# A change to a kernel

A Trainium2 kernel in raw Bass. Each change is traced through the code before it is run; then its result is given, and at the end why.

## The inputs

From the reference program:

~~~python
kernel_name = 'mk_xattn_seq_d2_seqx_r4_954af4'
~~~

The reference program's inputs, by name, type and shape:

~~~text
x: float32 [16, 256, 512]
ctx_2048: float32 [16, 256, 512]
mask_1x1xSxS2_fc1: float32 [1, 1, 256, 256]
mask_Bx1xSxS2_ff1: float32 [16, 1, 256, 256]
L0_xattn_ln1_s: float32 [512]
L0_xattn_ln1_b: float32 [512]
L0_xattn_w_qkv: float32 [512, 1536]
L0_xattn_b_qkv: float32 [1536]
L0_xattn_w_ao: float32 [512, 512]
L0_xattn_b_ao: float32 [512]
L0_xattn_ln2_s: float32 [512]
L0_xattn_ln2_b: float32 [512]
L0_xattn_w_q: float32 [512, 512]
L0_xattn_b_q: float32 [512]
L0_xattn_w_kv: float32 [512, 1024]
L0_xattn_b_kv: float32 [1024]
L0_xattn_w_co: float32 [512, 512]
L0_xattn_b_co: float32 [512]
L0_xattn_ln3_s: float32 [512]
L0_xattn_ln3_b: float32 [512]
L0_xattn_w1: float32 [512, 2048]
L0_xattn_b1: float32 [2048]
L0_xattn_w2: float32 [2048, 512]
L0_xattn_b2: float32 [512]
L1_xattn_ln1_w: float32 [512]
L1_xattn_ln1_b: float32 [512]
L1_xattn_ln2_w: float32 [512]
L1_xattn_ln2_b: float32 [512]
L1_xattn_maa_x: float32 [512]
L1_xattn_maa_w: float32 [512]
L1_xattn_maa_k: float32 [512]
L1_xattn_maa_v: float32 [512]
L1_xattn_maa_r: float32 [512]
L1_xattn_maa_g: float32 [512]
L1_xattn_maa_w1: float32 [512, 160]
L1_xattn_maa_w2: float32 [5, 32, 512]
L1_xattn_time_decay: float32 [512]
L1_xattn_decay_w1: float32 [512, 64]
L1_xattn_decay_w2: float32 [64, 512]
L1_xattn_faaaa: float32 [32, 16, 1]
L1_xattn_Wr: float32 [512, 512]
L1_xattn_Wk: float32 [512, 512]
L1_xattn_Wv: float32 [512, 512]
L1_xattn_Wg: float32 [512, 512]
L1_xattn_Wo: float32 [512, 512]
L1_xattn_gn_w: float32 [512]
L1_xattn_gn_b: float32 [512]
L1_xattn_fmaa_k: float32 [512]
L1_xattn_fmaa_r: float32 [512]
L1_xattn_fWk: float32 [512, 512]
L1_xattn_fWr: float32 [512, 512]
L1_xattn_fWv: float32 [512, 512]
~~~

## The kernel

This version passes the check below. Parts that the changes do not touch are left out, as marked.

~~~python
from contextlib import ExitStack
import numpy as np
from concourse import mybir
F32 = mybir.dt.float32
F32R = mybir.dt.float32r
ALU = mybir.AluOpType
ACT = mybir.ActivationFunctionType
AX = mybir.AxisListType.X
P = 128
B, T, C = 16, 256, 512
KC = C // P
TC = T // P
NH, HD = 16, 32
HPC = P // HD
FF = 4 * C
FC = FF // P
RH, RS = 32, 16
DM, NMIX = 32, 5
DD = 64
# ... lines 20 to 32 left out
class Units:
    def __init__(self, uses):
        self.uses = uses
        self.at = {name: i for i, (name, _, _) in enumerate(uses)}
        self.per = {}
        self.order = {}
        for name, _, reader in uses:
            self.per[reader] = self.per.get(reader, 0) + 1
            self.order[name] = self.per[reader]
    def filled(self, it, name):
        return it * len(self.uses) + (self.at[name] + 1)
# ... lines 44 to 61 left out
def layernorm_stats(nc, x, stats, mv, ve):
    for tc in range(TC):
        nc.vector.bn_stats(stats[:, tc, :], x[:, tc, :])
    nc.vector.drain()
    for tc in range(TC):
        nc.vector.bn_aggr(mv[:, tc, :], stats[:, tc, :])
    nc.vector.drain()
    return nc.vector.tensor_scalar(ve[:, :], mv[:, :, 1], EPS, None, ALU.add)
def layernorm_apply(nc, x, mv, rstd, xhat):
    for tc in range(TC):
# ... lines 72 to 77 stand in the diff
    B_Q, B_K, B_V = ("b_q", "b_qx"), ("b_k", "b_kx"), ("b_v", "b_vx")
    SELF, CROSS = 0, 1
    LT = 3
    FILLS = {0: ["q3"], 1: ["k2"], 2: ["k3"], 3: ["ctx2"], 4: ["ctx3", "v0"], 5: ["v1"], 6: ["out0", "encT0"], 7: ["lnT0", "lnT1"], 8: ["encT1"], 9: ["out1", "q0"], 10: ["k0"], 11: ["ctx0", "q1"], 12: ["k1"], 13: ["q2"], 14: ["ctx1"]}
    AT = {"xb": 1, "root": 4, "stats": 4, "apply": 6}
    SPLIT_AT = {"q": (2, 3, 7, 8), "k": (2, 3, 4, 5), "v": (10, 11, 12, 13), "o": (12, 13, 14, 15)}
    PART = {"attn": ("k2", "q3", "k3", "v0", "v1", "ctx0", "ctx1"), "lag": ("ctx2", "ctx3", "out0", "out1"),
            "front": ("encT0", "encT1", "lnT0", "lnT1", "q0", "k0", "q1", "k1", "q2")}
    PART_OF = {name: part for part, names in PART.items() for name in names}
    SHIFT = {"attn": 0, "lag": -1, "front": 1}
    units = Units([(name, i % 4, "act" if name in ("lnT0", "lnT1", "v0", "v1") else "dve")
                   for i, name in enumerate(name for n in range(NH) for name in FILLS.get(n, []))])
    with ExitStack() as ctx:
        def sb(name, *shape, dtype=F32):
            return ctx.enter_context(nc.sbuf_tensor(tag + name, list(shape), dtype))
        def split(name, *shape):
            return sb(name + "_high", *shape, dtype=F32R), sb(name + "_low", *shape, dtype=F32R)
        def sem(name):
            return ctx.enter_context(nc.semaphore(tag + name))
        x_in = w["x_in"]
        xb = sb("xb", P, TC, C)
        lnT = sb("lnT", P, KC, T)
        ln_parts = split("ln", P, KC, T)
        enc = sb("enc", P, TC, C)
        src_parts = (ln_parts, split("enc", P, KC, T))
        parts_qk = sb("parts_qk", P, 2, 4, 2, T, dtype=F32R)
        HIGH, LOW = {"q": 1, "k": 2}, {"q": 0, "k": 3}
        SLOTS = (slice(1, 3), slice(1, 4, 2), slice(0, 3, 2))
# ... lines 106 to 112 stand in the diff
        t = sb("t", P, 2, TC, T)
        prob = sb("prob", P, 4, TC, T)
        probT = sb("probT", P, 2 * HPC, TC, T)
        raw = sb("raw", P, 3, 2, C)
        stage = {"q": prob[:, :, :, :].rearrange("p c s t -> p c (s t)"),
                 "k": probT[:, 0:KC, :, :].rearrange("p c s t -> p c (s t)"),
                 "v": probT[:, KC:2 * KC, :, :].rearrange("p c s t -> p c (s t)"),
                 "o": raw[:, 0:2, :, :].rearrange("p a c n -> p (a c) n")}
        HALVES = [(name, i) for name in "kqvo" for i in range(2)]
# ... lines 122 to 124 left out
        stats = sb("stats", P, TC, 6)
# ... lines 126 to 131 left out
        ps_t = ctx.enter_context(nc.psum_tensor(tag + "ps_t", [P, 2, TC, T], F32))
        row_loaded, x_loaded, xb_loaded = sem("row_loaded"), sem("x_loaded"), sem("xb_loaded")
        enc_loaded, mask_loaded, out_stored = sem("enc_loaded"), sem("mask_loaded"), sem("out_stored")
        mask_released = sem("mask_released")
        filled = sem("filled")
        emptied = {"act": sem("emptied_act"), "dve": sem("emptied_dve")}
        stats_ready, rstd_ready, xhat_ready = sem("stats_ready"), sem("rstd_ready"), sem("xhat_ready")
        xb_ready, out_ready = sem("xb_ready"), sem("out_ready")
        weight_loaded, half_loaded = {n: sem("loaded_" + n) for n in weights}, [sem(f"half_loaded_{i}") for i in range(3)]
        weight_high, weight_split = sem("weight_high"), {n: sem("split_" + n) for n in weights}
        high_ready, ln_split, qk_split = sem("high_ready"), sem("ln_split"), sem("qk_split")
        stacked = [sem(f"stacked_{g}") for g in range(HPC)]
# ... lines 144 to 149 stand in the diff
        weights_d = {"q": ((d["w_qkv"], 0), (d["w_q"], 0)), "k": ((d["w_qkv"], 1), (d["w_kv"], 0)),
                     "v": ((d["w_qkv"], 2), (d["w_kv"], 1)), "o": ((d["w_ao"], 0), (d["w_co"], 0))}
        def head(k, h):
            return k * NH + (h + 1)
        def behind(k, n, lag):
# ... lines 155 to 160 stand in the diff
        QK = [name for name in SPLIT if name[0] in "qk"]
        LATE = len([name for name in QK if PART_OF[name] == "attn"])
        def high_done(k, name):
            return (k + 1) * len(SPLIT) + (SPLIT.index(name) + 1)
        def iterations(engine, body):
            body(-1, {"front": SELF})
            body(0, {"attn": SELF, "front": SELF})
            with engine.Fori(1, B - 1) as k:
                body(k, {"attn": SELF, "lag": SELF, "front": SELF})
            body(B - 1, {"attn": SELF, "lag": SELF, "front": CROSS})
            body(B, {"attn": CROSS, "lag": SELF, "front": CROSS})
            with engine.Fori(B + 1, 2 * B - 1) as k:
                body(k, {"attn": CROSS, "lag": CROSS, "front": CROSS})
            body(2 * B - 1, {"attn": CROSS, "lag": CROSS})
            body(2 * B, {"lag": CROSS})
        def quarter(name, c, phase):
            high, low = [x[:, c, :] for x in weights[name]]
# ... lines 178 to 183 stand in the diff
            return [(name, SPLIT_AT[name].index(n)) for name in names
                    if isinstance(k, int) and k == meet[name] and n in SPLIT_AT[name]]
        with nc.Block() as block:
            @block.sync
            def _(sp):
                def matrix(name, phase):
                    src, third = weights_d[name][phase]
                    return src.rearrange("(c p) n -> p c n", p=P)[:, :, third * C:(third + 1) * C]
                def load_weight(name):
                    sp.dma_start(stage[name], matrix(name, SELF)).then_inc(weight_loaded[name], 16)
                sp.sem_inc(out_stored, 16)
                sp.dma_start(x_in[:, :, :], x_d[0]).then_inc(x_loaded, 16)
                load_weight("q")
                sp.dma_start(w["ident"][:, :], d["ident"]).then_inc(dsem["ident"], 16)
                sp.dma_start(w["cols"][:, :], d["cols"]).then_inc(dsem["cols"], 16)
# ... lines 199 to 205 left out
                def stack_up(split, pair):
                    sp.wait_ge(qk_split, split)
# ... lines 208 to 216 left out
                def second_pair(k):
                    stack_up((k + 1) * 2 * KC, 1)
                def load_x(k, phase, buffer, loaded):
                    if phase == SELF:
                        src = x_d[k]
                    else:
                        sp.wait_ge(out_stored, 16 * (k - B) + 32)
                        src = x2_d[k - B]
                    sp.dma_start(buffer[:, :, :], src).then_inc(loaded, 16)
                def load_front(k, phase):
                    sp.wait_ge(filled, units.filled(k - 1, "lnT1"))
                    load_x(k, phase, x_in, x_loaded)
                    if phase == CROSS:
                        sp.wait_ge(filled, units.filled(k - 1, "encT1"))
                        sp.dma_start(enc[:, :, :], enc_d[k - B]).then_inc(enc_loaded, 16)
# ... lines 232 to 238 left out
                def store(k, phase):
                    sp.wait_ge(out_ready, k + 1)
                    dst = x2_d[k] if phase == SELF else x3_d[k - B]
                    sp.dma_start(dst, xb[:, :, :]).then_inc(out_stored, 16)
                def load_half(name, i):
                    at = HALVES.index((name, i))
                    if at < 3:
                        sp.wait_ge(weight_split["o"], KC)
                    else:
                        before, half = HALVES[at - 3]
                        sp.wait_ge(weight_split[before], KC + 2 * half + 2)
                    sp.dma_start(raw[:, at % 3, :, :], matrix(name, CROSS)[:, 2 * i:2 * i + 2, :]
                                 ).then_inc(half_loaded[at % 3], 16)
# ... lines 252 to 277 left out
                second_pair(B)
# ... lines 279 to 282 left out
                with sp.Fori(B + 1, 2 * B - 1) as k:
                    load_front(k + 1, CROSS)
                    second_pair(k)
                    load_mask(k + 1)
# ... lines 287 to 295 stand in the diff
                sp.wait_ge(out_stored, (2 * B + 1) * 16)
            @block.gpsimd
            def _(pool):
                nc.gpsimd.memset(w["neghalf"][:, :], -0.5)
                nc.gpsimd.drain()
                def split_quarter(name, c, phase):
                    high, low, whole = quarter(name, c, phase)
                    if phase == SELF:
                        pool.wait_ge(weight_loaded[name], 16)
                    else:
                        pool.wait_ge(filled, units.filled(*LAST_USE[name]))
                        at = HALVES.index((name, c // 2))
                        pool.wait_ge(half_loaded[at % 3], 16 * (at // 3) + 16)
                    nc.gpsimd.tensor_copy(high, whole)
                    nc.gpsimd.drain()
                    nc.gpsimd.tensor_tensor(low, whole, high, ALU.subtract).then_inc(weight_split[name], 1)
                def body(k, parts):
                    for n in range(NH):
                        if n == AT["xb"] and "lag" in parts:
                            pool.wait_ge(xb_loaded, 16 * k)
                            nc.gpsimd.tensor_tensor(xb[:, :, :], xb[:, :, :],
                                                    row_out[:, parts["lag"], :].unsqueeze(1).to_broadcast([P, TC, C]),
                                                    ALU.add).then_inc(xb_ready, 1)
                        kk, h = behind(k, n, 1)
                        if ("lag" if n < 1 else "attn") in parts:
                            pool.wait_ge(rsum_ready, head(kk, h))
# ... lines 322 to 328 stand in the diff
                        for name, c in quarters_at(k, n, ("q", "v", "o")):
                            split_quarter(name, c, CROSS)
                    if isinstance(k, int) and k == -1:
# ... lines 332 to 337 left out
            def _(act):
                act.wait_ge(dsem["cols"], 16)
                act.sem_inc(emptied["act"], units.per["act"])
                def high_quarter(name, c, phase):
                    high, low, whole = quarter(name, c, phase)
                    if phase == SELF:
                        act.wait_ge(weight_loaded[name], 16)
                    else:
                        act.wait_ge(filled, units.filled(*LAST_USE[name]))
                        at = HALVES.index((name, c // 2))
                        act.wait_ge(half_loaded[at % 3], 16 * (at // 3) + 16)
                    nc.scalar.copy(high, whole).then_inc(weight_high, 1)
                for c in range(KC):
                    high_quarter("q", c, SELF)
                def move(k, name, phase):
# ... lines 353 to 355 left out
                    if name[:-1] == "encT":
                        act.wait_ge(filled, units.filled(k + 1, name))
                        nc.scalar.copy(src_parts[phase][0][:, 2 * i:2 * i + 2, :], two).then_inc(high_ready, 1)
                    elif name[:-1] == "lnT":
                        act.wait_ge(filled, units.filled(k + 1, name))
# ... lines 361 to 367 left out
                    elif name[0] == "v":
                        act.wait_ge(filled, units.filled(k + 1, name))
                        nc.scalar.copy(v[:, i, :], u).then_inc(emptied["act"], 1)
                    elif name[0] in "qk":
                        act.wait_ge(filled, units.filled(k + 1, name))
# ... lines 373 to 375 left out
                    else:
                        act.wait_ge(filled, units.filled(k + 1, name))
                        nc.scalar.activation(ctx_parts[0][:, i, :], u[:, 0:T], ACT.Identity,
                                             bias=col(w["cols"], B_V[phase], i)).then_inc(high_ready, 1)
                def body(k, parts):
                    for n in range(NH):
# ... lines 382 to 389 left out
                        if ("lag" if n < LT else "attn") in parts:
                            act.wait_ge(pt_filled, head(kk, h))
                            g = h // HPC
                            if not first(kk) or g >= 2:
                                act.wait_ge(filled, units.filled(kk + 1, f"ctx{(g + 2) % 4}"))
                            nc.scalar.copy(probT[:, h % (2 * HPC), :, :], ps_t[:, h % 2, :, :]).then_inc(pt_copied, 1)
                        for name in FILLS.get(n, []):
# ... lines 397 to 400 left out
                            else:
                                nc.scalar.drain()
# ... lines 403 to 408 stand in the diff
                dve.sem_inc(emptied["dve"], units.per["dve"])
                def low_quarter(name, c, phase):
                    high, low, whole = quarter(name, c, phase)
                    dve.wait_ge(weight_high, KC * phase + c + 1)
                    nc.vector.tensor_tensor(low, whole, high, ALU.subtract).then_inc(weight_split[name], 1)
# ... lines 414 to 420 left out
                def move(k, name, parts):
# ... lines 422 to 430 left out
                    if name[:-1] == "lnT":
                        dve.wait_ge(emptied["act"], units.emptied(k + 1, name))
                        high, low = [x[:, 2 * i:2 * i + 2, :] for x in ln_parts]
                        nc.vector.tensor_tensor(low, lnT[:, 2 * i:2 * i + 2, :], high, ALU.subtract).then_inc(ln_split, 1)
                    elif name[:-1] == "encT":
                        dve.wait_ge(high_ready, high_done(k, name))
                        high, low = [x[:, 2 * i:2 * i + 2, :] for x in src_parts[phase]]
                        nc.vector.tensor_tensor(low, u.rearrange("p (a n) -> p a n", a=2), high,
                                                ALU.subtract).then_inc(emptied["dve"], 1)
                    elif name[:-1] == "out":
                        if i == 0:
                            dve.wait_ge(xb_ready, k)
                        dve.wait_ge(filled, units.filled(k + 1, name))
                        nc.vector.tensor_tensor(xb[:, i, :], u, xb[:, i, :], ALU.add).then_inc(emptied["dve"], 1)
# ... lines 445 to 447 left out
                    else:
# ... lines 449 to 451 left out
                        else:
                            high, low = [parts_qk[:, i // 2, x[name[0]], i % 2, :] for x in (HIGH, LOW)]
                            bias = B_Q if name[0] == "q" else B_K
                        nc.vector.scalar_tensor_tensor(low, u[:, 0:T], col(w["cols"], bias[phase], i), high, ALU.add,
                                                       ALU.subtract).then_inc(emptied["dve"], 1)
# ... lines 457 to 459 left out
                def body(k, parts):
# ... lines 461 to 464 left out
                    for n in range(NH):
                        if "attn" in parts:
                            dve.wait_ge(s_filled, head(k, n))
                            if not first(k) or n >= 2:
# ... lines 469 to 477 left out
                        kk, h = behind(k, n, 1)
# ... lines 479 to 488 stand in the diff
                                for c in range(KC):
# ... lines 490 to 495 stand in the diff
                        move(k, name, parts)
                iterations(dve, body)
            @block.tensor
            def _(pe):
                pe.wait_ge(dsem["ident"], 16)
# ... lines 501 to 507 left out
                def fill(k, name, phase):
# ... lines 509 to 511 left out
                    if what in ("encT", "lnT"):
                        if what == "lnT":
                            pe.wait_ge(xhat_ready, k + 2)
                        else:
                            pe.wait_ge(enc_loaded, 16 * (k - B) + 32)
                        src = x_in if what == "lnT" else enc
# ... lines 518 to 522 left out
                    elif what in ("q", "k"):
                        if name == "q0":
                            pe.wait_ge(weight_split["q"], KC * (phase + 1))
                            pe.wait_ge(ln_split, 2 * k + 4)
                        if name == "k0":
                            pe.wait_ge(weight_split["k"], KC * (phase + 1))
                            if phase == CROSS:
                                pe.wait_ge(emptied["dve"], units.emptied(k + 1, "encT1"))
                        op = product(u[:, 0:T], [x[:, :, i * P:(i + 1) * P] for x in weights[what]],
                                     ln_parts if what == "q" else src_parts[phase])
                    elif what == "v":
                        if i == 0:
                            pe.wait_ge(weight_split["v"], KC * (phase + 1))
                        op = product(u, [x[:, :, i * P:(i + 1) * P] for x in src_parts[phase]], weights["v"])
                    elif what == "out":
                        if i == 0:
                            pe.wait_ge(weight_split["o"], KC * (phase + 1))
# ... lines 540 to 552 left out
                    op.then_inc(filled, 1)
                def body(k, parts):
                    for n in range(NH):
# ... lines 556 to 575 left out
                        for name in FILLS.get(n, []):
# ... lines 577 to 580 left out
                            else:
                                nc.tensor.drain()
                                pe.wait_ge(emptied[reader], value)
                                pe.sem_inc(filled, 1)
                iterations(pe, body)
def phase_b(nc, d, w, dsem):
    with ExitStack() as ctx:
        def sb(name, *shape, dtype=F32):
            return ctx.enter_context(nc.sbuf_tensor("b_" + name, list(shape), dtype))
        def split(name, *shape):
            return sb(name + "_high", *shape, dtype=F32R), sb(name + "_low", *shape, dtype=F32R)
        def sem(name):
            return ctx.enter_context(nc.semaphore("b_" + name))
        NU = FC // 2
        units = Units([(f"up{i}", i % 6, "act") for i in range(NU)] +
                      [("down0", 6, "dve"), ("lnT0", 2, "act"), ("lnT1", 3, "act"), ("down1", 7, "dve")])
        x_in = w["x_in"]
        xb = sb("xb", P, TC, C)
        x4 = sb("x4", P, TC, C)
        shared = sb("shared", P, 6, C * TC)
        lnT = shared[:, 0, :].rearrange("p (c n) -> p c n", c=KC)
        h, hh = [shared[:, i:i + 2, :].rearrange("p s (u a n) -> p (s u) a n", u=2, a=2) for i in (1, 3)]
# ... lines 603 to 609 stand in the diff
        rstd = sb("rstd", P, TC)
# ... lines 611 to 617 stand in the diff
        stats_ready, rstd_ready, xhat_ready = sem("stats_ready"), sem("rstd_ready"), sem("xhat_ready")
        xb_ready, x4_ready = sem("xb_ready"), sem("x4_ready")
        inner_ready, tanh_ready, gelu_ready = sem("inner_ready"), sem("tanh_ready"), sem("gelu_ready")
        gelu_high, gelu_split = sem("gelu_high"), sem("gelu_split")
# ... lines 622 to 649 stand in the diff
                    sp.dma_start(x_in[:, :, :], x_d[it + 1]).then_inc(x_loaded, 16)
                    sp.wait_ge(x4_ready, it + 1)
                    sp.dma_start(x4_d[it], x4[:, :, :]).then_inc(x4_stored, 16)
                sp.dma_start(xb[:, :, :], x_d[B - 1]).then_inc(x_loaded, 16)
                sp.wait_ge(filled, units.filled(B - 1, "lnT1"))
                sp.dma_start(x_in[:, :, :], x4_d[0]).then_inc(dsem["x_next"], 16)
                sp.wait_ge(x4_ready, B)
                sp.dma_start(x4_d[B - 1], x4[:, :, :]).then_inc(x4_stored, 16)
                sp.wait_ge(x4_stored, (B + 1) * 16)
            @block.gpsimd
            def _(pool):
# ... lines 661 to 686 stand in the diff
                def take_lnT(it):
                    for a in range(2):
                        name = f"lnT{a}"
                        act.wait_ge(filled, units.filled(it + 1, name))
# ... lines 691 to 695 left out
                        nc.scalar.copy(ln_parts[0][:, 2 * a:2 * a + 2, :],
                                       lnT[:, 2 * a:2 * a + 2, :]).then_inc(emptied["act"], 1)
                def item(it, last):
# ... lines 699 to 704 stand in the diff
                            for c in range(2):
                                bias = col(w["cols"], "b1", 2 * i + c)
# ... lines 707 to 712 stand in the diff
                            nc.scalar.activation(s, s, ACT.Tanh, scale=GELU_A).then_inc(tanh_ready, 1)
                        if i >= 2:
                            j = i - 2
                            act.wait_ge(gelu_ready, it * NU + (j + 1))
                            nc.scalar.copy(act_parts[0][:, 2 * j:2 * j + 2, :],
# ... lines 718 to 744 stand in the diff
                        dve.wait_ge(emptied["act"], units.emptied(it + 1, f"lnT{a}"))
                        high, low = [x[:, 2 * a:2 * a + 2, :] for x in ln_parts]
                        nc.vector.tensor_tensor(low, lnT[:, 2 * a:2 * a + 2, :], high, ALU.subtract).then_inc(ln_split, 1)
                def gelu(it):
                    for i in range(NU + 2):
                        if i < NU:
                            dve.wait_ge(emptied["act"], units.emptied(it + 1, f"up{i}"))
                            s = hh[:, i % 4, :, :]
# ... lines 753 to 758 stand in the diff
                            dve.wait_ge(tanh_ready, it * NU + i)
                            nc.vector.scalar_tensor_tensor(act2[:, j % 2, :, :], hh[:, j % 4, :, :], 1.0,
                                                           h[:, j % 4, :, :], ALU.add, ALU.mult).then_inc(gelu_ready, 1)
                        if i >= 2:
                            j = i - 2
                            dve.wait_ge(gelu_high, it * NU + (j + 1))
                            high, low = [x[:, 2 * j:2 * j + 2, :] for x in act_parts]
                            nc.vector.tensor_tensor(low, act2[:, j % 2, :, :], high, ALU.subtract).then_inc(gelu_split, 1)
                def item(it, last):
                    gelu(it)
                    normalise(it + 1)
                    for tc in range(TC):
                        name = f"down{tc}"
                        if tc == 0:
                            dve.wait_ge(xb_ready, it + 1)
                            dve.wait_ge(x4_stored, 16 * it + 16)
                        dve.wait_ge(filled, units.filled(it + 1, name))
                        nc.vector.scalar_tensor_tensor(x4[:, tc, :], ps[:, units.unit(name), :], 0.5, xb[:, tc, :],
                                                       ALU.mult, ALU.add).then_inc(emptied["dve"], 1)
                        if tc == 0 and not last:
# ... lines 779 to 789 stand in the diff
            def _(pe):
                def unit(it, name):
# ... lines 792 to 794 left out
                def triple(out, stationary, moving, start, stop):
                    (sh, sl), (mh, ml) = stationary, moving
                    nc.tensor.matmul(out, sh, mh, start=start, stop=False)
                    nc.tensor.matmul(out, sh, ml, start=False, stop=False)
                    return nc.tensor.matmul(out, sl, mh, start=False, stop=stop)
# ... lines 800 to 807 stand in the diff
                                                         x_in[:, tc, (2 * a + c) * P:(2 * a + c + 1) * P],
                                                         w["ident"][:, :])
                        op.then_inc(filled, 1)
# ... lines 811 to 824 stand in the diff
                                nc.tensor.drain()
                                pe.sem_inc(filled, 2)
                            else:
# ... lines 828 to 833 stand in the diff
                                        [x[:, m, :] for x in w2_parts], m == 0, m == FC - 1)
                        op.then_inc(filled, 1)
                pe.sem_inc(filled, NU + 1)
# ... lines 837 to 844 stand in the diff
    MIX = ("w", "k", "r", "v", "g")
# ... lines 846 to 848 left out
    AT = {"y": 1, "variance": 2, "root": 2, "norm": 2, "gate": 3, "ln2_root": 6, "ln2_norm": 8, "sxc": 8, "scale_k": 9, "scale_r": 11, "add_k": 9, "add_r": 9, "out": 15, "ln1_stats": 11, "ln1_root": 10, "ln1_norm": 12, "sx": 12, "scale_x": 14, "add_x": 13, "rk": 6}
# ... lines 850 to 864 left out
    units, units_0 = table(FILLS), table(FILLS_0)
# ... lines 866 to 876 left out
    with ExitStack() as ctx:
        def sb(name, *shape, dtype=F32):
            return ctx.enter_context(nc.sbuf_tensor("c_" + name, list(shape), dtype))
        def sem(name):
            return ctx.enter_context(nc.semaphore("c_" + name))
# ... lines 882 to 885 left out
        x_in = w["x_in"]
# ... lines 887 to 920 left out
        acc = ctx.enter_context(nc.psum_tensor("c_acc", [P, KC, T], F32))
        vb = ctx.enter_context(nc.psum_tensor("c_vb", [P, KC, T], F32))
        ps = ctx.enter_context(nc.psum_tensor("c_ps", [P, 4, 2 * T], F32))
        weights_loaded = {n: sem(n + "_loaded") for n in WEIGHTS_C}
# ... lines 925 to 929 left out
        x_loaded, x5_loaded, s0_loaded, out_stored = sem("x_loaded"), sem("x5_loaded"), sem("s0_loaded"), sem("out_stored")
        filled = sem("filled")
        emptied = {"act": sem("emptied_act"), "dve": sem("emptied_dve")}
        stats_ready = {n: sem(n + "_stats_ready") for n in norm}
        rstd_ready = {n: sem(n + "_rstd_ready") for n in norm}
        xhat_ready = {n: sem(n + "_xhat_ready") for n in norm}
# ... lines 936 to 957 left out
        def half(k, n, i):
            return k * 2 * RS + (2 * n + i + 1)
        def first(k):
            return isinstance(k, int) and k == 0
# ... lines 962 to 980 left out
        with nc.Block() as block:
            @block.sync
            def _(sp):
# ... lines 984 to 992 left out
                def load_weight(n):
                    dst = mix2[DD:2 * DD, 2, :] if n == "decay_w2" else w[n][0:P]
                    if n == "Wv":
                        dst = g2T[:, :, :, :].rearrange("p a (c b) n -> p (a c) (b n)", b=2)
# ... lines 997 to 1049 left out
            def _(pool):
# ... lines 1051 to 1058 left out
                def inverse_deviation(name, count):
                    _, mv, ve, rstd, shift = norm[name]
                    pool.wait_ge(stats_ready[name], count)
                    nc.gpsimd.tensor_tensor(rstd[:, :], ve[:, :], neghalf[:, :], ALU.pow)
                    nc.gpsimd.drain()
                    nc.gpsimd.tensor_tensor(shift[:, :], shift[:, :], rstd[:, :], ALU.mult).then_inc(rstd_ready[name], 1)
# ... lines 1065 to 1135 left out
            def _(act):
# ... lines 1137 to 1155 left out
                def late_weights():
                    act.wait_ge(weights_loaded["Wv"], 16)
                    staged = g2T[:, :, :, :].rearrange("p a (c b) n -> p (a c) (b n)", b=2)
                    for m in range(KC):
                        for i in range(4):
                            at = m * P + 32 * ((i + 2 * (m // 2)) % 4)
# ... lines 1162 to 1168 left out
                def normalise(name, src, dst):
                    _, _, _, rstd, shift = norm[name]
                    for tc in range(TC):
                        op = nc.scalar.activation(dst[:, tc, :], src[:, tc, :], ACT.Identity, bias=shift[:, tc:tc + 1],
                                                  scale=rstd[:, tc:tc + 1])
                    op.then_inc(xhat_ready[name], 1)
# ... lines 1175 to 1300 left out
            def _(dve):
# ... lines 1302 to 1309 left out
                def constants():
                    dve.wait_ge(consts_loaded, 16)
                    nc.vector.scalar_tensor_tensor(centre[:, :], same_in[:, :], -1.0 / RS, w["ident"][:, :], ALU.mult, ALU.add)
                    low, high = [w["ident"][:, i * 64:(i + 1) * 64].unsqueeze(2).to_broadcast([P, 64, RS]) for i in range(2)]
# ... lines 1314 to 1316 left out
                def begin_norm(name, src, tc):
                    stats, mv, ve, _, shift = norm[name]
# ... lines 1319 to 1473 left out
            def _(pe):
# ... lines 1475 to 1492 left out
                def weights(name):
# ... lines 1494 to 1519 left out
                def fill(k, name, other):
                    what, i = (name[:-1], int(name[-1])) if name not in ("t", "Xt") else ("t", 0)
                    u = channels(k, name)
                    if what in ("g", "k", "r", "v"):
                        m = MIX.index(what)
                        at = (MIX_0 if before(k, 0) else MIX).index(what)
# ... lines 1526 to 1598 left out
                def take(k, names, parts, par):
                    for name in names:
# ... lines 1601 to 1608 left out
                        else:
                            nc.tensor.drain()
                            pe.sem_inc(filled, 1)
                def broadcast_v(k, n, i, par):
# ... lines 1613 to 1615 left out
                    if not first(k) or n > 0:
                        pe.wait_ge(scanned, half(k, n - 1, i))
# ... lines 1618 to 1655 left out
WEIGHTS_C = {"maa_w1": (KC, NMIX * DM), "decay_w1": (KC, DD), "decay_w2": (C,), "Wk": (KC, C),
             "Wr": (KC, C), "Wv": (KC, C), "Wg": (KC, C), "Wo": (KC, C), "fWk": (KC, C),
             "fWr": (KC, C), "fWv": (KC, C)}
def build_program(nc, d, out):
    with ExitStack() as ctx:
        def sb(name, *shape):
            return ctx.enter_context(nc.sbuf_tensor("w_" + name, list(shape), F32))
        w = {"ident": sb("ident", P, P), "cols": sb("cols", P, NCOL), "neghalf": sb("neghalf", P, TC)}
        w["x_in"] = sb("x_in", P, TC, C)
        dsem = {n: ctx.enter_context(nc.semaphore("loaded_" + n)) for n in ("ident", "cols", "x_next")}
# ... lines 1666 to 1673 stand in the diff
    from concourse.bass_utils import run_bass_kernel_spmd
    g = {k: np.asarray(v) for k, v in inputs.items()}
    L0 = {k[9:]: v for k, v in g.items() if k.startswith("L0_xattn_")}
    L1 = {k[9:]: v for k, v in g.items() if k.startswith("L1_xattn_")}
    vectors = {
        "ln1_s": L0["ln1_s"], "ln1_b": L0["ln1_b"], "b_q": L0["b_qkv"][:C], "b_k": L0["b_qkv"][C:2 * C], "b_v": L0["b_qkv"][2 * C:],
        "ln2_s": L0["ln2_s"], "ln2_b": L0["ln2_b"], "b_qx": L0["b_q"], "b_kx": L0["b_kv"][:C], "b_vx": L0["b_kv"][C:],
# ... lines 1681 to 1683 left out
        "time_decay": L1["time_decay"], "faaaa": L1["faaaa"].reshape(C), "gn_w": L1["gn_w"], "gn_b": L1["gn_b"], "fmaa_k": L1["fmaa_k"],
# ... lines 1685 to 1721 left out
~~~

## The check

Each version is built for the chip and then run in the instruction-level simulator with its race detector on. The run must end, and the outputs must be finite and agree with the reference within bounds. A version can fail by a data race, a semaphore race, a deadlock, NaN or inf, wrong values, a read of memory that it has not written, or a refusal by the build. The simulator fills memory that was never written with NaN and refuses most reads of bytes that still belong to an earlier tile.

## Change 1, to the kernel above

~~~diff
--- before.py
+++ after.py
@@ -72,6 +72,8 @@
         last = nc.vector.tensor_scalar(xhat[:, tc, :], x[:, tc, :], mv[:, tc, 0:1], rstd[:, tc:tc + 1],
                                        ALU.subtract, ALU.mult)
     return last
+def flat_parts(x):
+    return x[:, :, :].rearrange("p c n -> p (c n)")
 def attentions(nc, d, w, dsem):
     tag = "a_"
     LN_S, LN_B = ("ln1_s", "ln2_s"), ("ln1_b", "ln2_b")
@@ -106,7 +108,9 @@
         stack = sb("stack", 3 * HD, 2, HPC, KC, T, dtype=F32R)
         v = sb("v", P, TC, C)
         ctx_parts = split("ctx", P, KC, T)
-        weights = {n: split("w_" + n, P, KC, C) for n in ("q", "k", "v", "o")}
+        weights = {n: [flat_parts(x)[:, i * KC * C:(i + 1) * KC * C].rearrange("p (c n) -> p c n", c=KC) for i in range(2)]
+                   for n, x in zip("qk", w["w1_first"])}
+        weights.update({n: split("w_" + n, P, KC, C) for n in ("v", "o")})
         mask_in = sb("mask_in", P, TC, T)
         mask = sb("mask", P, TC, T)
         mneg = sb("mneg", P, TC, T)
@@ -144,6 +148,7 @@
         s_filled, t_ready = sem("s_filled"), sem("t_ready")
         exp_done, rsum_ready, prob_ready = sem("exp_done"), sem("rsum_ready"), sem("prob_ready")
         pt_filled, pt_copied = sem("pt_filled"), sem("pt_copied")
+        w1_loaded, w1_high = [sem(f"w1_loaded_{c}") for c in range(KC)], sem("w1_high")
         x_d, x2_d, x3_d, enc_d = [d[n].rearrange("b (c p) n -> b p c n", p=P) for n in ("x", "x2", "x3", "ctx_2048")]
         mask_d = d["mask_cross"].rearrange("b o (c p) n -> b p (o c) n", p=P)
         self_d = d["mask_self"].rearrange("a o (c p) n -> p (a o c) n", p=P)
@@ -155,6 +160,8 @@
             return (k, n - lag) if n >= lag else (k - 1, n - lag + NH)
         def first(k):
             return isinstance(k, int) and k == 0
+        def normed(k, parts):
+            return "front" in parts or isinstance(k, int) and k == 2 * B - 1
         def present(name, parts):
             return PART_OF[name] in parts and not (name[:-1] == "encT" and parts["front"] == SELF)
         SPLIT = [name for n in range(NH) for name in FILLS.get(n, []) if name[:-1] in ("q", "k", "ctx", "encT")]
@@ -178,6 +185,13 @@
             if phase == SELF:
                 return high, low, stage[name][:, c, :]
             return high, low, raw[:, HALVES.index((name, c // 2)) % 3, c % 2, :]
+        W1_AT = (4, 5, 6, 7, 8, 9, 10, 11)
+        def w1_stage(c):
+            return raw[:, c, :, :] if c < 3 else enc[:, :, :]
+        def w1_eighths(k, n):
+            for i in [W1_AT.index(n)] if isinstance(k, int) and k == 2 * B - 1 and n in W1_AT else []:
+                high, low = [x[:, i // 2, i % 2 * C:i % 2 * C + C] for x in w["w1_first"]]
+                yield i, high, low, w1_stage(i // 2)[:, i % 2, :]
         LAST_USE = {"q": (B, "q3"), "k": (B, "k3"), "v": (B, "v1"), "o": (B + 1, "out1")}
         def quarters_at(k, n, names):
             meet = {"q": B - 1, "k": B - 1, "v": B - 1, "o": B}
@@ -287,9 +301,14 @@
                     store(k - 1, CROSS)
                     load_xb(k, CROSS)
                     first_pair(k + 1)
-                second_pair(2 * B - 1)
                 sp.wait_ge(filled, units.filled(2 * B - 1, "lnT1"))
                 sp.dma_start(x_in[:, :, :], x3_d[0]).then_inc(dsem["x_next"], 16)
+                for c in range(KC):
+                    if c == 3:
+                        sp.wait_ge(filled, units.filled(2 * B - 1, "encT1"))
+                    sp.dma_start(w1_stage(c), d["w1"].rearrange("(c p) (h a n) -> p c h a n", p=P, h=2, a=2)[:, c, 0, :, :]
+                                 ).then_inc(w1_loaded[c], 16)
+                second_pair(2 * B - 1)
                 store(2 * B - 2, CROSS)
                 load_xb(2 * B - 1, CROSS)
                 store(2 * B - 1, CROSS)
@@ -322,7 +341,7 @@
                             nc.gpsimd.tensor_tensor(prob[:, h % 4, :, :], prob[:, h % 4, :, :],
                                                     rsums[:, h, :].unsqueeze(2).to_broadcast([P, TC, T]),
                                                     ALU.mult).then_inc(prob_ready, 1)
-                        if n == AT["root"] and "front" in parts:
+                        if n == AT["root"] and normed(k, parts):
                             pool.wait_ge(stats_ready, k + 2)
                             nc.gpsimd.tensor_tensor(rstd[:, :], ve[:, :], w["neghalf"][:, :],
                                                     ALU.pow).then_inc(rstd_ready, 1)
@@ -403,6 +422,10 @@
                                 act.sem_inc(high_ready if name in SPLIT else emptied["act"], 1)
                         for name, c in quarters_at(k, n, ("k",)):
                             high_quarter(name, c, CROSS)
+                        for i, high, _, whole in w1_eighths(k, n):
+                            act.wait_ge(filled, units.filled(k + 1, "k3"))
+                            act.wait_ge(w1_loaded[i // 2], 16)
+                            nc.scalar.copy(high, whole).then_inc(w1_high, 1)
                 iterations(act, body)
             @block.vector
             def _(dve):
@@ -479,10 +502,13 @@
                         if ("lag" if n < 1 else "attn") in parts:
                             dve.wait_ge(exp_done, head(kk, h))
                             nc.vector.reciprocal(rsums[:, h, :], psums[:, h, :]).then_inc(rsum_ready, 1)
-                        if n == AT["stats"] and "front" in parts:
-                            dve.wait_ge(x_loaded, 16 * k + 32)
+                        if n == AT["stats"] and normed(k, parts):
+                            if "front" in parts:
+                                dve.wait_ge(x_loaded, 16 * k + 32)
+                            else:
+                                dve.wait_ge(dsem["x_next"], 16)
                             layernorm_stats(nc, x_in, stats, mv, ve).then_inc(stats_ready, 1)
-                        if n == AT["apply"] and "front" in parts:
+                        if n == AT["apply"] and normed(k, parts):
                             dve.wait_ge(rstd_ready, k + 2)
                             layernorm_apply(nc, x_in, mv, rstd, x_in).then_inc(xhat_ready, 1)
                             if isinstance(k, int) and k == -1:
@@ -490,6 +516,9 @@
                                     low_quarter("q", c, SELF)
                         for name, c in quarters_at(k, n - 1, ("k",)):
                             low_quarter(name, c, CROSS)
+                        for i, high, low, whole in w1_eighths(k, n - 1):
+                            dve.wait_ge(w1_high, i + 1)
+                            nc.vector.tensor_tensor(low, whole, high, ALU.subtract)
                         for name in FILLS.get(n - 1, []):
                             move(k, name, parts)
                     for name in FILLS.get(NH - 1, []):
@@ -603,7 +632,8 @@
         act2 = shared[:, 5, :].rearrange("p (u a n) -> p u a n", u=2, a=2)
         ln_parts = split("ln", P, KC, T)
         act_parts = split("act", P, FC, T)
-        w1_parts, w2_parts = split("w1", P, KC, FF), split("w2", P, FC, C)
+        HALF = FF // 2
+        w1_parts, w2_parts = (w["w1_first"], split("w1", P, KC, HALF)), split("w2", P, FC, C)
         stats = sb("stats", P, TC, 6)
         mv = sb("mv", P, TC, 2)
         ve = sb("ve", P, TC)
@@ -611,7 +641,7 @@
         row_b2 = sb("row_b2", P, C)
         ps = ctx.enter_context(nc.psum_tensor("b_ps", [P, 8, 512], F32))
         row_loaded, x_loaded, x4_stored = sem("row_loaded"), sem("x_loaded"), sem("x4_stored")
-        weights_loaded = [sem(f"weights_loaded_{i}") for i in range(4)]
+        weights_loaded = [sem(f"weights_loaded_{i}") for i in range(KC + FC // 2)]
         weight_high, weight_split, ln_split = sem("weight_high"), sem("weight_split"), sem("ln_split")
         filled = sem("filled")
         emptied = {"act": sem("emptied_act"), "dve": sem("emptied_dve")}
@@ -622,28 +652,37 @@
         x_d = d["x3"].rearrange("b (c p) n -> b p c n", p=P)
         x4_d = d["x4"].rearrange("b (c p) n -> b p c n", p=P)
         w1_d, w2_d = [d[n].rearrange("(c p) n -> p c n", p=P) for n in ("w1", "w2")]
-        HALF = FF // 2
-        pieces = [(w1_d[:, c, half * HALF:(half + 1) * HALF], [x[:, c, half * HALF:(half + 1) * HALF] for x in w1_parts])
-                  for half in range(2) for c in range(KC)]
+        pieces = [(w1_d[:, c, HALF:FF], [x[:, c, :] for x in w1_parts[1]]) for c in range(KC)]
         pieces += [(w2_d[:, 2 * i:2 * i + 2, :],
                     [x[:, 2 * i:2 * i + 2, :].rearrange("p c n -> p (c n)") for x in w2_parts])
                    for i in range(FC // 2)]
-        W1, W2 = range(2 * KC), range(2 * KC, 2 * KC + FC // 2)
+        W1, W2 = range(KC), range(KC, KC + FC // 2)
         def stage(i):
-            return shared[:, i % 4 + (1 if i in W2 else 0), :]
+            if i in W1:
+                return shared[:, 1 + i, :]
+            return [flat_parts(x4), flat_parts(xb), flat_parts(x_in), shared[:, 0, :]][i % 4]
+        def first(it):
+            return isinstance(it, int) and it == 0
+        def before_first(it):
+            return isinstance(it, int) and it < 0
         with nc.Block() as block:
             @block.sync
             def _(sp):
                 sp.sem_inc(x4_stored, 16)
                 sp.sem_inc(x_loaded, 16)
                 for i, (src, _) in enumerate(pieces):
-                    if i >= 4:
-                        sp.wait_ge(weight_split, i - 3 if i in W1 else i - 2)
+                    if i == KC + 2:
+                        sp.wait_ge(filled, units.filled(0, "lnT1"))
+                    if i == KC + 3:
+                        sp.wait_ge(ln_split, 2)
+                    if i >= KC + 4:
+                        sp.wait_ge(weight_split, i - 3)
                     dst = stage(i)
                     if i in W2:
                         dst = dst.rearrange("p (c n) -> p c n", c=2)
-                    sp.dma_start(dst, src).then_inc(weights_loaded[i % 4], 16)
+                    sp.dma_start(dst, src).then_inc(weights_loaded[i], 16)
                 sp.dma_start(row_b2[:, :], d["rows"][ROWS.index("b2")].partition_broadcast(P)).then_inc(row_loaded, 16)
+                sp.wait_ge(weight_split, len(pieces))
                 with sp.Fori(0, B - 1) as it:
                     sp.wait_ge(filled, units.filled(it, "lnT1"))
                     sp.dma_start(xb[:, :, :], x_d[it]).then_inc(x_loaded, 16)
@@ -661,26 +700,23 @@
                 def inverse_deviation(k):
                     pool.wait_ge(stats_ready, k)
                     nc.gpsimd.tensor_tensor(rstd[:, :], ve[:, :], w["neghalf"][:, :], ALU.pow).then_inc(rstd_ready, 1)
-                inverse_deviation(1)
                 pool.wait_ge(row_loaded, 16)
                 with pool.Fori(0, B - 1) as it:
                     pool.wait_ge(x_loaded, 32 * it + 48)
                     nc.gpsimd.tensor_tensor(xb[:, :, :], xb[:, :, :],
                                             row_b2[:, :].unsqueeze(1).to_broadcast([P, TC, C]),
                                             ALU.add).then_inc(xb_ready, 1)
-                    inverse_deviation(it + 2)
+                    inverse_deviation(it + 1)
                 pool.wait_ge(x_loaded, 32 * B)
                 nc.gpsimd.tensor_tensor(xb[:, :, :], xb[:, :, :],
                                         row_b2[:, :].unsqueeze(1).to_broadcast([P, TC, C]),
                                         ALU.add).then_inc(xb_ready, 1)
-                inverse_deviation(B + 1)
+                inverse_deviation(B)
             @block.scalar
             def _(act):
-                def high_parts(which):
-                    for i in which:
-                        act.wait_ge(weights_loaded[i % 4], 16 * (i // 4 + 1))
-                        nc.scalar.copy(pieces[i][1][0], stage(i)).then_inc(weight_high, 1)
-                    act.wait_ge(weight_split, which[-1] + 1)
+                def high_part(i):
+                    act.wait_ge(weights_loaded[i], 16)
+                    nc.scalar.copy(pieces[i][1][0], stage(i)).then_inc(weight_high, 1)
                 act.sem_inc(emptied["act"], units.per["act"] + NU)
                 def halves(name):
                     return ps[:, units.unit(name), :].rearrange("p (a n) -> p a n", a=2)
@@ -699,6 +735,10 @@
                     for i in range(NU + 2):
                         if i < NU:
                             name = f"up{i}"
+                            if first(it) and i == 0:
+                                for j in W1:
+                                    high_part(j)
+                                act.wait_ge(weight_split, len(W1))
                             act.wait_ge(filled, units.filled(it + 1, name))
                             if i >= 4:
                                 act.wait_ge(gelu_ready, it * NU + (i - 3))
@@ -707,6 +747,8 @@
                                 nc.scalar.activation(h[:, i % 4, c, :], halves(name)[:, c, :], ACT.Identity, bias=bias)
                                 op = nc.scalar.activation(hh[:, i % 4, c, :], halves(name)[:, c, :], ACT.Square, bias=bias)
                             op.then_inc(emptied["act"], 1)
+                            if first(it):
+                                high_part(W2[i])
                         if 1 <= i <= NU:
                             act.wait_ge(inner_ready, it * NU + i)
                             s = hh[:, (i - 1) % 4, :, :]
@@ -718,27 +760,25 @@
                                            act2[:, j % 2, :, :]).then_inc(gelu_high, 1)
                     if not last:
                         take_lnT(it)
-                high_parts(W1)
                 take_lnT(-1)
-                high_parts(W2)
-                with act.Fori(0, B - 1) as it:
+                item(0, False)
+                with act.Fori(1, B - 1) as it:
                     item(it, False)
                 item(B - 1, True)
             @block.vector
             def _(dve):
                 dve.sem_inc(emptied["dve"], 2 * units.per["dve"])
-                def low_parts(which):
-                    for i in which:
-                        high, low = pieces[i][1]
-                        dve.wait_ge(weight_high, i + 1)
-                        nc.vector.tensor_tensor(low, stage(i), high, ALU.subtract).then_inc(weight_split, 1)
+                def low_part(i):
+                    high, low = pieces[i][1]
+                    dve.wait_ge(weight_high, i + 1)
+                    nc.vector.tensor_tensor(low, stage(i), high, ALU.subtract).then_inc(weight_split, 1)
                 def normalise(s):
-                    if isinstance(s, int):
-                        dve.wait_ge(dsem["x_next"], 32 if s == B else 16)
-                    if not isinstance(s, int) or s < B:
+                    if isinstance(s, int) and s == B:
+                        dve.wait_ge(dsem["x_next"], 32)
+                    else:
                         dve.wait_ge(x_loaded, 32 * s + 16)
                     layernorm_stats(nc, x_in, stats, mv, ve).then_inc(stats_ready, 1)
-                    dve.wait_ge(rstd_ready, s + 1)
+                    dve.wait_ge(rstd_ready, s)
                     layernorm_apply(nc, x_in, mv, rstd, x_in).then_inc(xhat_ready, 1)
                 def split_lnT(it):
                     for a in range(2):
@@ -753,6 +793,8 @@
                             nc.vector.tensor_scalar(s, s, GELU_B, 1.0, ALU.mult, ALU.add)
                             nc.vector.drain()
                             nc.vector.tensor_tensor(s, s, h[:, i % 4, :, :], ALU.mult).then_inc(inner_ready, 1)
+                            if first(it):
+                                low_part(W2[i])
                         if 1 <= i <= NU:
                             j = i - 1
                             nc.vector.drain()
@@ -779,11 +821,11 @@
                             split_lnT(it)
                     nc.vector.drain()
                     dve.sem_inc(x4_ready, 1)
-                normalise(0)
-                low_parts(W1)
                 split_lnT(-1)
-                low_parts(W2)
-                with dve.Fori(0, B - 1) as it:
+                for i in W1:
+                    low_part(i)
+                item(0, False)
+                with dve.Fori(1, B - 1) as it:
                     item(it, False)
                 item(B - 1, True)
             @block.tensor
@@ -800,8 +842,8 @@
                 def transposes(it):
                     for a in range(2):
                         u = unit(it, f"lnT{a}").rearrange("p (a n) -> p a n", a=2)
-                        if a == 0:
-                            pe.wait_ge(xhat_ready, it + 2)
+                        if a == 0 and not before_first(it):
+                            pe.wait_ge(xhat_ready, it + 1)
                         for c in range(2):
                             for tc in range(TC):
                                 op = nc.tensor.transpose(u[:, c, tc * P:(tc + 1) * P],
@@ -811,14 +853,15 @@
                 def item(it, last):
                     pe.wait_ge(ln_split, 2 * it + 2)
                     for i in range(NU):
+                        if first(it) and i == NU // 2:
+                            pe.wait_ge(weight_split, len(W1))
                         u = unit(it, f"up{i}").rearrange("p (a n) -> p a n", a=2)
                         for a in range(2):
                             at = (2 * i + a) * P
                             for c in range(KC):
-                                op = triple(u[:, a, :], [x[:, c, at:at + P] for x in w1_parts],
+                                op = triple(u[:, a, :], [x[:, c, at % HALF:at % HALF + P] for x in w1_parts[at // HALF]],
                                             [x[:, c, :] for x in ln_parts], c == 0, c == KC - 1)
                         op.then_inc(filled, 1)
-                    pe.wait_ge(weight_split, len(pieces))
                     for tc in range(TC):
                         if tc == 1:
                             if last:
@@ -828,6 +871,8 @@
                                 transposes(it)
                         u = unit(it, f"down{tc}")
                         for m in range(FC):
+                            if first(it) and tc == 0 and m % 2 == 0:
+                                pe.wait_ge(weight_split, len(W1) + m // 2 + 1)
                             if tc == 0 and m % 2 == 0:
                                 pe.wait_ge(gelu_split, it * NU + (m // 2 + 1))
                             op = triple(u, [x[:, m, tc * P:(tc + 1) * P] for x in act_parts],
@@ -837,8 +882,8 @@
                 transposes(-1)
                 nc.tensor.drain()
                 pe.sem_inc(filled, 1)
-                pe.wait_ge(weight_split, len(W1))
-                with pe.Fori(0, B - 1) as it:
+                item(0, False)
+                with pe.Fori(1, B - 1) as it:
                     item(it, False)
                 item(B - 1, True)
 def phase_c(nc, d, out, w, dsem):
@@ -1666,8 +1711,10 @@
         d["x2"] = nc.dram_tensor("x2", (B, T, C), F32, kind="Internal").ap()
         d["x3"] = nc.dram_tensor("x3", (B, T, C), F32, kind="Internal").ap()
         d["x4"] = nc.dram_tensor("x4", (B, T, C), F32, kind="Internal").ap()
-        attentions(nc, d, w, dsem)
-        phase_b(nc, d, w, dsem)
+        with ExitStack() as first:
+            w["w1_first"] = [first.enter_context(nc.sbuf_tensor("w1_first_" + n, [P, KC, FF // 2], F32R)) for n in ("high", "low")]
+            attentions(nc, d, w, dsem)
+            phase_b(nc, d, w, dsem)
         phase_c(nc, d, out, w, dsem)
 def kernel(**inputs):
     import concourse.bacc as bacc
~~~

### Trace

1. Hunks, in the diff's order.
- `flat_parts`: flattens `[P, c, n]` to `[P, c*n]`.
- Attention `weights`: q and k become views of `w["w1_first"]`; v and o stay allocated.
- New semaphores `w1_loaded[0..3]` and `w1_high`.
- `normed`: adds k = 2B-1 to the layernorm.
- `w1_stage`, `w1_eighths`: stage w1 in `raw` (c<3) and `enc` (c=3), at n = 4..11 of body 2B-1.
- sp tail: w1 loads put after the `x_next` load; `second_pair(2B-1)` moved behind them.
- pool root, act high and dve stats/apply/low parts of the above.
- Phase b: `w1_parts` is a pair of halves; there are 12 pieces and 12 `weights_loaded`. W1 is staged in `shared[1..4]`, W2 in x4, xb, x_in, `shared[0]`. Waits on sp, pool counts, act/dve piece splitting inside item 0, and PE waits change.
- `build_program`: allocates `w1_first`, two `[P, 4, 1024]` F32R tensors.

2. Space. Phase a loses four tensors of 4*512*4 = 8 KiB and gains two of 16 KiB: 32 KiB either way. Phase b had 2*32 KiB for w1; now it has 2*16 KiB plus the shared 32 KiB: equal. No growth. Semaphores rise by 5 in phase a and 8 in phase b; about 44 named sems in phase a is well below the 256 that the Trainium skill's overview gives.

3. Views. `zip("qk", w["w1_first"])` gives q both halves of the high tensor and k both halves of the low one. Slices are 0:2048 and 2048:4096, rearranged to `[P, 4, 512]`. `quarter` unpacks two elements; `x[:, c, :]` and `x[:, :, i*P:(i+1)*P]` fit. The dict order is still q, k, v, o. Closed.

4. Do the w1 writes land while q or k weights are still read? High eighths overwrite q, low eighths k. Body 2B-1 has parts attn and lag, so only q3 (n=0), k2 (n=1) and k3 (n=2) remain; q0..q2, k0, k1 belong to "front", which is absent. Act waits `units.filled(k + 1, "k3")`, with the same body-to-index offset as its moves' `filled(k + 1, name)`. Matmuls complete in program order by the tensor engine page, so this covers q3 too. Dve waits `w1_high >= i+1`, which follows that act wait. Body 2B only has lag: the out units use o. Closed.

5. Staging in `raw`. The last earlier users are the cross halves. For v, q and o, pool reads, drains and increments `weight_split`; for k, act reads and dve increments after `weight_high`. PE waits on `weight_split[...] >= 2*KC` at cross q0, k0, v0 and out0, the last in body B+1. The sp loads wait for `filled(2B-1, "lnT1")`, which is filled in body 2B-2, later. With B=16, 2B-2 = 30 against 17. Ordered.

6. Staging in `enc`. `load_front(2B-1)` fills enc for the last item; PE transposes it at body 2B-2, n=6 and 8, counted as it = 2B-1. The c==3 load waits `filled(2B-1, "encT1")`. No later item loads enc, since `load_front(k+1)` ends at 2B-1. The source slice is `[P, 2, 512]`, columns 0..1023 of row block c, matching `raw[:, c, :, :]` and enc. Eighth i takes columns i%2*512 of block i//2, on both sides. Closed.

7. Does moving `second_pair(2B-1)` hang? The waits ahead of it are on body 2B-2's lnT1 and encT1 (n=7, 8). `first_pair(2B-1)`, already behind sp, handles data of the same body or later, and nothing in body 2B-2 needs `second_pair(2B-1)`. The preceding waits are therefore reachable. The DMAs do not hold the sequencer.

8. Lockstep of act and dve in body 2B-1. Act copies eighth i after its moves at n=4+i; dve takes it at n=5+i, just before the moves of n-1. Dve already depends there on act's `high_ready` for ctx moves of n-1, so the lag is the same. Act's `w1_loaded` depends only on sp waits from body 2B-2. No cycle.

9. Extra layernorm. Body k makes stats count k+2: body -1 gives 1, body 2B-2 gives 2B, body 2B-1 gives 2B+1. Pool and dve use k+2 too. Dve waits `x_next >= 16` before reading x_in. `ve` is rewritten after dve had waited on the previous rstd; `rstd` after stats_ready, behind the previous apply. Register k makes `isinstance` false, so the loops are unchanged. x_in enters phase b already normalised. Is phase b's PE read ordered? The two are in separate Blocks, and phase b's allocation on phase a's released bytes needs the same boundary. Dve's later `out_ready` increments, waited for by sp before its last store, also follow both x_in and the low w1 writes. Closed.

10. Phase b start. PE filled: 9 + 2 transposes + 1 = 12; lnT1 of it=0 is position 10, so 11. sp loads pieces 0..3 to shared slots 1..4, piece 4 to x4, 5 to xb, none read yet. Piece 6 to x_in waits filled 11: transposes done. Piece 7 to shared[0] (lnT) waits ln_split 2, which follows both act's and dve's reads of lnT. Piece 8 waits weight_split 5 (piece 4 done), 9 waits 6, 10 waits 7, 11 waits 8. Slots repeat every four, so this matches.

11. h and hh are shared[1..4]. Act in item 0 does four high parts, then `wait_ge(weight_split, 4)` before writing h. Dve does `split_lnT(-1)`, then four low parts. Act's `take_lnT(-1)` precedes these. Consistent, no cycle.

12. W2 splitting. At i act empties up_i, then high_part(4+i); dve issues inner_ready, then low_part(4+i). Act i=1 then waits inner_ready 1, given by dve i=0. Act i=4 needs piece 8, loaded after weight_split 5 from dve i=0. Act i waits gelu_ready i-1, given by dve at i-1, which needs weight_high from act at i-1. Progress holds. At i=7 piece 11 needs weight_split 8, from dve i=3.

13. Reuse after staging. sp waits weight_split 12 before loading xb and x_in(1). Dve writes x4 after PE's down0, which required all of W2 split. Act rewrites lnT in take_lnT(0) after gelu_ready 8, issued by dve after low_part(11). act2 (slot 5) was never a stage. Closed.

14. Phase b counts. x_loaded: 16 + xb + x_in = 48 = 32*1+16 for normalise(1) and pool's 32*0+48. Neither wait can be filled by the next xb load, since sp first waits x4_ready 1. Pool's inverse counts are 1..B-1, then B; dve uses s; PE transposes(it) waits it+1 and skips it for -1. normalise(B) waits x_next 32. Each matches.

15. PE weights. i=0..3 give columns 0..1023 from `w1_parts[0]`; i=4..7 use `at % 1024` from `w1_parts[1]` after weight_split 4. down0 at even m waits 4+m//2+1: m=0 → 5, m=14 → 12. Later items run under Fori(1, B-1), then B-1, after item 0. All 16 items are covered. Piece shapes are `[P, 1024]` on stage, high and low. Pool touches no PSUM, and the new ACT/DVE operands lie in SBUF.

16. Weighing. No fault found. The riskiest new access is the overwrite of the q/k weights by w1 in body 2B-1, closed by `act.wait_ge(filled, units.filled(k + 1, "k3"))`. Next is x_in and lnT as W2 stages, closed by the `filled` and `ln_split` waits. The remaining doubt is in left-out lines, such as other users of raw or enc. The forecast is a pass.

Verdict before the run: it passes the check (chance of passing: 88 in 100).

### Result

The version passed the check. It also gave the right result on a Trainium2 chip.

## Why change 1 passed

A near version failed with a semaphore race:

~~~text
SemaphoreRace: Activation (I-6164) waits for semaphore $152 b_weights_loaded_0 >= 16, which can be met by SP (I-6074) (incremented it to 16) and also by SP (I-6078) (incremented it to 32): on hardware the wait may pass after either.
~~~

From that version to this one:

~~~diff
--- before.py
+++ after.py
@@ -642,5 +642,5 @@
         ps = ctx.enter_context(nc.psum_tensor("b_ps", [P, 8, 512], F32))
         row_loaded, x_loaded, x4_stored = sem("row_loaded"), sem("x_loaded"), sem("x4_stored")
-        weights_loaded = [sem(f"weights_loaded_{i}") for i in range(4)]
+        weights_loaded = [sem(f"weights_loaded_{i}") for i in range(KC + FC // 2)]
         weight_high, weight_split, ln_split = sem("weight_high"), sem("weight_split"), sem("ln_split")
         filled = sem("filled")
@@ -681,5 +681,5 @@
                     if i in W2:
                         dst = dst.rearrange("p (c n) -> p c n", c=2)
-                    sp.dma_start(dst, src).then_inc(weights_loaded[i % 4], 16)
+                    sp.dma_start(dst, src).then_inc(weights_loaded[i], 16)
                 sp.dma_start(row_b2[:, :], d["rows"][ROWS.index("b2")].partition_broadcast(P)).then_inc(row_loaded, 16)
                 sp.wait_ge(weight_split, len(pieces))
@@ -716,5 +716,5 @@
             def _(act):
                 def high_part(i):
-                    act.wait_ge(weights_loaded[i % 4], 16 * (i // 4 + 1))
+                    act.wait_ge(weights_loaded[i], 16)
                     nc.scalar.copy(pieces[i][1][0], stage(i)).then_inc(weight_high, 1)
                 act.sem_inc(emptied["act"], units.per["act"] + NU)
~~~

The easiest place to break was the count for phase b's staged weights. `sp` waits on nothing before pieces 0 to 5, since its first wait is at `i == KC + 2`, that is 6. Waits on `weight_split` start only at piece 8.

With four semaphores indexed `i % 4`, piece 4 increments the same one as piece 0 while `act` may still stand at its wait for 16. The near version's message names this: `b_weights_loaded_0 >= 16` can be met by I-6074 (to 16) or I-6078 (to 32), likely pieces 0 and 4. Piece 5 has the same fault on the next semaphore. Pieces 6 and 7 wait only on `filled` and `ln_split`, which do not show that `act` passed its waits for pieces 2 and 3.

The kernel before the change shared four semaphores safely, because `sp` waited `weight_split` from piece 4 on, and that followed `act`'s read. Now `weights_loaded = [sem(f"weights_loaded_{i}") for i in range(KC + FC // 2)]` gives 12 semaphores for 12 pieces, each incremented once and awaited at 16.

The rule comes from the message. The Trainium skill's DMA page agrees: two DMAs in flight on one semaphore can fill a count before the earlier data has landed. Early data on a chip from the near version: not run.

The trace in hindsight. The forecast was right, but no step tested the deciding risk. Step 1 lists "12 `weights_loaded`" and step 10 notes that pieces 4 and 5 go out unguarded, yet the two were never joined. Step 16's ranking omits it.

Step 2, "about 44 named sems in phase a": the printed names make 46 after the change (41 before, plus 5), without `dsem`'s 3. It stays far below 256.

These counts recount correctly: `filled` 11 and 12, `weight_split` 5 to 8 for pieces 8 to 11, `x_loaded` 48, `rstd_ready` 1 to B.

Step 7 rests partly on the left-out `stack_up` body, and step 9 on the boundary between the two Blocks. The pass settles, for this run, the doubt about other users of `raw` and `enc`.

To carry over. When a change drops the waits that held back later DMAs, recheck every completion semaphore those DMAs share: the next increment that the reader's wait does not count must be ordered after that wait or after the increments that the wait counts, or each DMA in flight needs its own semaphore.
